# A change to a kernel

A Trainium2 kernel in Tile. Each change is traced through the code before it is run; then its result is given, and at the end why.

## The inputs

From the reference program:

~~~python
kernel_name = 'mk_gnn_ffn_d2_gnn_r32_a70c26'
~~~

The reference program's inputs, by name, type and shape:

~~~text
x: float32 [3125, 256]
src: int32 [50000]
dst: int32 [50000]
L0_gnn_W1_l: float32 [256, 256]
L0_gnn_b1: float32 [256]
L0_gnn_W1_r: float32 [256, 256]
L0_gnn_W2_l: float32 [256, 256]
L0_gnn_b2: float32 [256]
L0_gnn_W2_r: float32 [256, 256]
L0_gnn_W3: float32 [256, 256]
L0_gnn_b3: float32 [256]
L0_ffn_gate_w: float32 [256, 16]
L0_ffn_gate_b: float32 [16]
L0_ffn_w1: float32 [16, 256, 512]
L0_ffn_w2: float32 [16, 256, 512]
L0_ffn_w3: float32 [16, 512, 256]
L1_gnn_W_static: float32 [3, 64, 64]
L1_gnn_b_static: float32 [3, 64]
L1_gnn_W1: float32 [256, 128]
L1_gnn_b1: float32 [128]
L1_gnn_W2: float32 [128, 64]
L1_gnn_b2: float32 [64]
L1_gnn_W_aggr: float32 [256, 256]
L1_gnn_b_aggr: float32 [256]
L1_ffn_Wg: float32 [256, 8]
L1_ffn_bg: float32 [8]
L1_ffn_W1: float32 [8, 256, 512]
L1_ffn_b1: float32 [8, 512]
L1_ffn_W2: float32 [8, 512, 256]
L1_ffn_b2: float32 [8, 256]
~~~

## The kernel

This version passes the check below. Parts that the changes do not touch are left out, as marked.

~~~python
from contextlib import ExitStack
import concourse.bass as bass
import concourse.tile as tile
from concourse import mybir
from concourse.masks import make_identity
from concourse._compat import with_exitstack
F32 = mybir.dt.float32
F32R = mybir.dt.float32r
BF16 = mybir.dt.bfloat16
F16 = mybir.dt.float16
F8 = mybir.dt.float8e4
I32 = mybir.dt.int32
AF = mybir.ActivationFunctionType
OP = mybir.AluOpType
AX = mybir.AxisListType
P = 128
N = 3125
D = 256
KD = D // P
E = 50000
NT = (N + P - 1) // P
NP = NT * P
LAST = N - (NT - 1) * P
PW = 512
TPP = PW // P
PANELS = [(c, min(PW, NP - c)) for c in range(0, NP, PW)]
EP = 125
NCH = E // EP
G = 4
KG = 2
CD = 64
EW = E // EP
ER = 16
NR16 = (E - P) // ER + 1
WN = 4
NW = NP // WN
WT = (NW + P - 1) // P
GW = 8
NG = (N + WN * GW - 1) // (WN * GW)
NF = NT * WN
EPS = 1e-5
NE0 = 16
NE1 = 8
@with_exitstack
def kernel_body(ctx: ExitStack, tc: tile.TileContext, a, out: bass.AP):
    nc = tc.nc
    consts = ctx.enter_context(tc.tile_pool(name="consts", bufs=1))
# ... lines 48 to 58 stand in the diff
    nc.vector.tensor_copy(ident16, ident)
    identr = consts.tile([P, P], F32, name="identr")
    nc.vector.tensor_copy(identr.bitcast(F32R), ident)
    fold = consts.tile([P, CD], F32, name="fold")
    nc.vector.tensor_add(fold, ident[:, :CD], ident[:, CD:])
    eps = consts.tile([P, 1], F32, name="eps")
    nc.vector.memset(eps, EPS)
    iota = consts.tile([P, P], F32, name="iota")
    nc.gpsimd.iota(iota, pattern=[[1, P]], base=0, channel_multiplier=0, allow_small_or_imprecise_dtypes=True)
    def row_of(pool, name, n):
        t = pool.tile([P, n], F32, name=f"row_{name}")
        ap = a[name]
        nc.scalar.dma_start(t, bass.AP(tensor=ap.tensor, offset=ap.offset, ap=[[0, P], [1, n]]))
        return t
    def weight(pool, name, n):
        t = pool.tile([P, KD, n], F32, name=f"w_{name}")
        nc.scalar.dma_start(t, a[name].rearrange("(k p) n -> p k n", p=P))
        return t
    deg = keep.tile([P, NT], F32, name="deg")
    rdeg = keep.tile([P, NT], F32, name="rdeg")
    dinv = keep.tile([P, NT], F32, name="dinv")
    scores0 = keep.tile([P, NT, NE0], F32, name="scores0")
# ... lines 81 to 226 stand in the diff
                        )
                    o = (w0 + 4 * b) * WN
                    nc.scalar.activation(
                        at8[:, :, o : o + 4 * WN].rearrange("p k (w r) -> p w k r", r=WN),
# ... lines 231 to 237 stand in the diff
            gw = c.enter_context(tc.tile_pool(name="gw", bufs=3))
            si = gk.tile([EP, NCH], I32, name="si")
            di = gk.tile([EP, NCH], I32, name="di")
            nc.sync.dma_start(si, a["src"].rearrange("(p c) -> p c", p=EP))
            nc.scalar.dma_start(di, a["dst"].rearrange("(p c) -> p c", p=EP))
            zw = NP // 5
            zero = gk.tile([P, zw], F32, name="zero")
            nc.vector.memset(zero, 0.0)
            for t in range(NT):
                (nc.sync, nc.scalar)[t % 2].dma_start(
                    at[t * P : (t + 1) * P, :].rearrange("p (a z) -> p a z", z=zw),
                    zero[:, None, :].to_broadcast([P, NP // zw, zw]),
                )
            nc.sync.dma_start(at[NP : NP + 1, :].rearrange("o (a z) -> (o a) z", z=zw), zero[: NP // zw])
            hi = gk.tile([EP, NCH], F32, name="hi")
            lo = gk.tile([EP, NCH], F32, name="lo")
            key = gk.tile([EP, NCH], F32, name="key")
            nc.vector.tensor_copy(hi, si)
            nc.vector.tensor_copy(lo, di)
            nc.vector.scalar_tensor_tensor(key, hi, float(NP), lo, op0=OP.mult, op1=OP.add)
            nc.vector.tensor_single_scalar(si, di, 7, op=OP.arith_shift_right)
            nc.vector.tensor_single_scalar(di, di, P - 1, op=OP.bitwise_and)
            nc.vector.tensor_copy(hi, si)
            nc.vector.tensor_copy(lo, di)
            col = gk.tile([P, P], F32, name="col")
            nc.gpsimd.iota(col, pattern=[[1, P]], base=0, channel_multiplier=-1, allow_small_or_imprecise_dtypes=True)
            before = gk.tile([P, P], F32, name="before")
# ... lines 265 to 268 left out
            pdeg = ps_one("pdeg", [P, NT])
            for g in range(NCH // G):
# ... lines 271 to 289 left out
                count = gw.tile([EP, G], F32, name="count", bufs=4)
# ... lines 291 to 298 left out
                for q in range(G):
                    nc.gpsimd.indirect_dma_start(
                        out=at_flat,
                        out_offset=bass.IndirectOffsetOnAxis(ap=place[:, q : q + 1], axis=0),
                        in_=count[:, q : q + 1],
                        in_offset=None,
# ... lines 305 to 324 left out
    def normalize(dst, x, n):
        mv = work.tile([P, TPP, 2], F32, name="mv")
        st = work.tile([P, TPP, 6], F32, name="st")
        for i in range(n):
            nc.vector.bn_stats(st[:, i, :], x[:, i, :])
            nc.vector.bn_aggr(mv[:, i, :], st[:, i, :])
        rstd = work.tile([P, TPP], F32, name="rstd")
        nc.scalar.activation(rstd[:, :n], mv[:, :n, 1], AF.Sqrt, bias=eps)
        nc.vector.reciprocal(rstd[:, :n], rstd[:, :n])
        for i in range(n):
            nc.vector.tensor_scalar(
                dst[:, i, :], x[:, i, :], mv[:, i, 0:1], rstd[:, i : i + 1], op0=OP.subtract, op1=OP.mult
            )
    def transpose_tile(dst, src):
        pt = ps_one("pt", [P, KD, P])
        for k in range(KD):
            nc.tensor.transpose(pt[:, k, :], src[:, k * P : (k + 1) * P], ident)
        nc.scalar.copy(dst, pt)
    def tiles_of(c0, w):
        return range(c0 // P, (c0 + w) // P)
    def rows_in(ap, c0, w):
        return ap[c0 : c0 + w, :].rearrange("(t p) d -> p t d", p=P)
    def product(ps, lhs, rhs, start=True, stop=True):
        for k in range(KD):
            nc.tensor.matmul(ps, lhs[:, k, :], rhs[:, k, :], start=(start and k == 0), stop=(stop and k == KD - 1))
    def load_x(pool, c0, w):
        x = pool.tile([P, TPP, D], F32, name="xp")
        n, m = w // P, min(N - c0, w) // P
        if m < n:
            nc.vector.memset(x[:, m, :], 0.0)
            nc.sync.dma_start(x[:LAST, m, :], a["x"][(NT - 1) * P :, :])
        if m:
            nc.sync.dma_start(x[:, :m, :], rows_in(a["x"], c0, m * P))
        return x
    def split(hi, lo, rows):
        nc.gpsimd.tensor_copy(hi.bitcast(F32R), rows)
        nc.gpsimd.tensor_sub(lo.bitcast(F32R), rows, hi)
# ... lines 362 to 368 left out
    def panel_of(exact, loads, c0, w, three=False):
# ... lines 370 to 381 left out
    def panel_across(exact, loads, c0, w):
        for j0 in range(0, NT, 2):
            js = range(j0, min(j0 + 2, NT))
            pb = ps_wide("pb")
            if exact:
                row = loads.tile([P, TPP, 2 * P], F32, tag="load", name="row", bufs=2)
# ... lines 388 to 403 left out
            src, dst = pb[:, : len(js), :w], bt[:, : len(js), :w]
# ... lines 405 to 410 left out
    def top2(s, n, small):
        def first_max(v, i):
# ... lines 413 to 415 left out
            nc.vector.tensor_tensor(hit, v, m[:, :, None].to_broadcast([P, NT, n]), OP.is_equal)
            nc.vector.scalar_tensor_tensor(
                hit, hit, -float(P), iota[:, None, :n].to_broadcast([P, NT, n]), op0=OP.mult, op1=OP.add
            )
            at_ = small.tile([P, NT], F32, name=f"at{i}")
            nc.vector.tensor_reduce(at_, hit, AX.X, OP.min)
            nc.vector.tensor_scalar(at_, at_, float(P), None, op0=OP.add)
            oh = small.tile([P, NT, n], F32, name=f"oh{i}")
            nc.vector.tensor_tensor(
                oh,
                iota[:, None, :n].to_broadcast([P, NT, n]),
                at_[:, :, None].to_broadcast([P, NT, n]),
                OP.is_equal,
            )
            return m, oh
        m1, oh1 = first_max(s, 1)
        rest = small.tile([P, NT, n], F32, name="rest")
        nc.vector.scalar_tensor_tensor(rest, oh1, -3e38, s, op0=OP.mult, op1=OP.add)
        m2, oh2 = first_max(rest, 2)
        return m1, oh1, m2, oh2
    def scores(s, xT, t, w, bias, n):
        pg = ps_one("pg", [P, n])
        product(pg, xT, w)
        nc.vector.tensor_add(s[:, t, :], pg, bias)
    class First:
        def __init__(self, c):
            self.pool = lambda name, bufs: c.enter_context(tc.tile_pool(name=name, bufs=bufs))
# ... lines 443 to 478 stand in the diff
            mine = f.n.tile([P, TPP, D], F32, name="mine")
            nc.sync.dma_start(mine[:, : w // P, :], rows_in(mine_of, c0, w))
            pa = ps_wide("pa")
            for k, blk in panel_of(exact, loads, c0, w):
                for m in range(KD):
                    for i in range(2):
                        nc.tensor.matmul(
# ... lines 486 to 491 stand in the diff
            for t in tiles_of(c0, w):
                o = t * P - c0
                pl = ps_one("pl", [P, D])
                product(pl, agg[:, :, o : o + P], wl)
                h = f.h.tile([P, D], F32, name="h")
                nc.vector.tensor_add(h, mine[:, o // P, :], bl)
                nc.vector.scalar_tensor_tensor(h, pl, rdeg[:, t : t + 1], h, op0=OP.mult, op1=OP.add)
                nc.scalar.activation(h, h, AF.Relu)
# ... lines 500 to 574 stand in the diff
    ones = consts.tile([P, P], F32, name="ones")
    nc.vector.memset(ones, 1.0)
    pcol = consts.tile([P, 1], F32, name="pcol")
    nc.gpsimd.iota(pcol, pattern=[[1, 1]], base=0, channel_multiplier=1, allow_small_or_imprecise_dtypes=True)
    valid = consts.tile([P, 1], F32, name="valid")
    nc.vector.tensor_scalar(valid, pcol, float(LAST), None, op0=OP.is_lt)
    node1 = consts.tile([P, NT], F32, name="node1")
    nc.gpsimd.iota(node1, pattern=[[P, NT]], base=1, channel_multiplier=1, allow_small_or_imprecise_dtypes=True)
    spare = consts.tile([P, 1], F32, name="spare")
    nc.vector.tensor_scalar(spare, pcol, float(N + 1), None, op0=OP.add)
    def blocks_of(n_exp):
        return (2 * N + n_exp * (P - 1)) // P
    def route(small, ohs, gates, n_exp):
        nb = blocks_of(n_exp)
        both = small.tile([P, NT, n_exp], F32, name="both")
        for oh in ohs:
            nc.vector.tensor_scalar(oh[:, NT - 1, :], oh[:, NT - 1, :], valid, None, op0=OP.mult)
        nc.vector.tensor_add(both, ohs[0], ohs[1])
        w = NT * n_exp
        flat = both.rearrange("p t e -> p (t e)")
        pt = ps_one("prefix", [P, w])
        nc.tensor.matmul(pt, tri, flat, start=True, stop=True)
        rank = small.tile([P, NT, n_exp], F32, name="rank")
        nc.vector.tensor_copy(rank.rearrange("p t e -> p (t e)"), pt)
        pc = ps_one("totals", [P, w])
        nc.tensor.matmul(pc, ones, flat, start=True, stop=True)
# ... lines 601 to 625 left out
        first = small.tile([P, n_exp], F32, name="first")
        nc.vector.tensor_sub(first, ends, nblk)
        nc.vector.tensor_scalar(first, first, float(P), None, op0=OP.mult)
# ... lines 629 to 641 left out
        mine = keep.tile([n_exp, nb], F32, name=f"mine{n_exp}")
        nc.vector.tensor_scalar(mine, exp, pcol[:n_exp], None, op0=OP.is_equal)
        pi = ps_one("rows", [P, 2, nb])
        for c, oh in enumerate(ohs):
            at_ = small.tile([P, NT, n_exp], F32, name="at_", bufs=2)
# ... lines 647 to 659 left out
            for t in range(NT):
                row = small.tile([P, P], F32, name="row", bufs=3)
# ... lines 662 to 685 left out
    def resident(pool, name, w):
        n_exp, rows, n = w.shape
# ... lines 688 to 691 left out
    def experts(hids, wts, xnd, xb, n_exp, idx, gate, expi, w_in, b_in, w_out, act, b_out=None, stay=()):
# ... lines 693 to 701 left out
        def begin(b):
# ... lines 703 to 715 left out
            nc.gpsimd.indirect_dma_start(
                out=xg, out_offset=None, in_=xnd[:, :],
                in_offset=bass.IndirectOffsetOnAxis(ap=idx[:, b : b + 1], axis=0),
# ... lines 719 to 727 left out
        def hidden(b, weights, bi, xg):
            xT = hids.tile([P, KD, P], F32, name="xT")
# ... lines 730 to 741 left out
        def finish(b, hid, weights):
# ... lines 743 to 745 left out
            hT = hids.tile([P, n_hid, P], F32, name="hTs")
# ... lines 747 to 749 left out
            po = ps_one("pe", [P, D])
# ... lines 751 to 754 left out
            if b_out is not None:
                mine, bo = b_out
# ... lines 757 to 763 left out
        nb = blocks_of(n_exp)
        register(0)
        ahead = [begin(0), begin(1)]
# ... lines 767 to 778 left out
    with ExitStack() as c:
        small = c.enter_context(tc.tile_pool(name="small0", bufs=1))
        s = scores0
        red = small.tile([P, NT], F32, name="red")
        nc.vector.tensor_reduce(red, s, AX.X, OP.max)
        nc.vector.tensor_sub(s, s, red[:, :, None].to_broadcast([P, NT, NE0]))
        nc.scalar.activation(s, s, AF.Exp)
        nc.vector.tensor_reduce(red, s, AX.X, OP.add)
        nc.vector.reciprocal(red, red)
        nc.vector.tensor_mul(s, s, red[:, :, None].to_broadcast([P, NT, NE0]))
        m1, oh1, m2, oh2 = top2(s, NE0, small)
        nc.vector.tensor_add(red, m1, m2)
        nc.vector.reciprocal(red, red)
        nc.vector.tensor_mul(m1, m1, red)
        nc.vector.tensor_mul(m2, m2, red)
        idx, gate, expi, _ = route(small, [oh1, oh2], [m1, m2], NE0)
    with ExitStack() as c:
        hids = c.enter_context(tc.tile_pool(name="hids0", bufs=2))
        wts = c.enter_context(tc.tile_pool(name="wts0", bufs=3))
        def silu_gate(hid, ph, bi):
            nc.scalar.activation(hid, ph[:, 0, :], AF.Silu)
            nc.vector.tensor_mul(hid, hid, ph[:, 1, :])
        experts(
            hids, wts, xnd0, xb0, NE0, idx, gate, expi,
            [a["L0_ffn_w1"], a["L0_ffn_w2"]], None, a["L0_ffn_w3"], silu_gate, stay=[w1_all],
        )
    ffn0.close()
# ... lines 806 to 821 stand in the diff
            split(g0[:, t0 : t0 + n, 0, :], g0[:, t0 : t0 + n, 1, :], g[:, :n, :])
        def second_graph(exact):
            one = F32 if exact else F32R
            with ExitStack() as c:
                loads = c.enter_context(tc.tile_pool(name="loads1", bufs=3))
                cw = c.enter_context(tc.tile_pool(name="cw1", bufs=1))
                gw = c.enter_context(tc.tile_pool(name="gw1", bufs=2))
                ws = cw.tile([P, 3, CD], F32, name="ws")
                for i in range(2):
                    nc.scalar.dma_start(
                        ws[i * CD : (i + 1) * CD], a["L1_gnn_W_static"].rearrange("i p q -> p i q")
                    )
                bs = row_of(cw, "L1_gnn_b_static", 3 * CD)
                bs2 = cw.tile([CD, 1], F32, name="bs2")
                nc.scalar.dma_start(bs2, a["L1_gnn_b_static"][2:3, :].rearrange("i (p o) -> p (i o)", o=1))
                wd1 = weight(cw, "L1_gnn_W1", P)
                bd1 = cw.tile([P, 1], F32, name="bd1")
                nc.scalar.dma_start(bd1, a["L1_gnn_b1"].rearrange("(p o) -> p o", o=1))
                wd2 = cw.tile([P, CD], F32, name="wd2")
                nc.scalar.dma_start(wd2, a["L1_gnn_W2"])
                bd2 = cw.tile([CD, 1], F32, name="bd2")
                nc.scalar.dma_start(bd2, a["L1_gnn_b2"].rearrange("(p o) -> p o", o=1))
                wa = weight(cw, "L1_gnn_W_aggr", D)
                ba = row_of(cw, "L1_gnn_b_aggr", D)
                gw1 = weight(cw, "L1_ffn_Wg", NE1)
                gb1 = row_of(cw, "L1_ffn_bg", NE1)
                def dynamic(c0, w):
                    pe = ps_one("pe1", [P, PW])
                    for k in range(KD):
                        nc.tensor.matmul(
                            pe[:, :w], wd1[:, k, :], xT[:, k, c0 : c0 + w], start=(k == 0), stop=(k == KD - 1)
                        )
                    e1 = gw.tile([P, PW], F32, tag="wide", name="e1")
                    nc.scalar.activation(e1[:, :w], pe[:, :w], AF.Gelu, bias=bd1)
                    pw = ps_one("pew", [CD, PW])
                    nc.tensor.matmul(pw[:, :w], wd2, e1[:, :w], start=True, stop=True)
                    ew = gw.tile([CD, PW], F32, name="ew")
                    nc.vector.tensor_scalar(ew[:, :w], pw[:, :w], bd2, None, op0=OP.add)
                    pd = ps_one("pd", [P, PW])
                    for j, bt in panel_across(exact, loads, c0, w):
                        nc.tensor.matmul(
                            pd[:, :w], xc[:, j].rearrange("p i q -> p (i q)").bitcast(one), bt,
                            start=(j == 0), stop=(j == NT - 1),
                        )
                    both = gw.tile([P, PW], F32, tag="wide", name="both")
                    nc.scalar.copy(both[:, :w], pd[:, :w])
                    pf = ps_one("pf", [CD, PW])
                    nc.tensor.matmul(pf[:, :w], fold, both[:, :w], start=True, stop=True)
                    nc.vector.tensor_mul(xT[:CD, 0, c0 : c0 + w], ew[:, :w], pf[:, :w])
                def finish(c0, w):
                    n, t0 = w // P, c0 // P
                    x = xp.tile([P, TPP, D], F32, name="x")
                    nc.sync.dma_start(x[:, :n, :], rows_in(xb0, c0, w))
                    for i in range(n):
                        po = ps_one("po", [P, D])
                        product(po, xT[:, :, c0 + i * P : c0 + (i + 1) * P], wa)
# ... lines 878 to 884 stand in the diff
                        nT = gw.tile([P, KD, P], F32, name="nT")
                        transpose_tile(nT, rows[:, i, :])
                        scores(scores1, nT, t0 + i, gw1, gb1, NE1)
                g = g0
                for i in range(3):
                    nxt = g1 if i == 0 else g0
                    for c0, w in PANELS:
                        n, t0 = w // P, c0 // P
                        pc = ps_wide("pc")[:, 0, :]
                        for k, blk in panel_of(exact, loads, c0, w, True):
                            nc.tensor.matmul(
                                pc[:, :w], g[:, k].rearrange("p i q -> p (i q)").bitcast(one), blk,
                                start=(k == 0), stop=False,
                            )
                        for t in tiles_of(c0, w):
                            o = t * P - c0
                            nc.tensor.matmul(
                                pc[:, o : o + P], g[:, t].rearrange("p i q -> p (i q)").bitcast(one), identr.bitcast(one),
                                start=False, stop=(o + P == w),
                            )
                        gT = gw.tile([P, PW], F32, tag="wide", name="gT")
                        nc.scalar.copy(gT[:, :w], pc[:, :w])
                        if i < 2:
                            pw = ps_one("pw", [P, TPP, CD])
                            for o in range(n):
                                nc.tensor.matmul(
                                    pw[:, o, :], gT[:, o * P : (o + 1) * P], ws[:, i, :], start=True, stop=True
# ... lines 912 to 923 left out
                        else:
                            pw = ps_one("pwT", [CD, PW])
# ... lines 926 to 933 left out
                            v = gw.tile([CD, PW], F32, tag="wide", name="vT")
# ... lines 935 to 950 left out
    with ExitStack() as c:
        small = c.enter_context(tc.tile_pool(name="small1", bufs=1))
        _, oh1, _, oh2 = top2(scores1, NE1, small)
        idx, gate, expi, mine = route(small, [oh1, oh2], None, NE1)
    with ExitStack() as c:
        hids = c.enter_context(tc.tile_pool(name="hids1", bufs=2))
# ... lines 957 to 992 left out
~~~

## The check

Each version is built for the chip and then run in the instruction-level simulator with its race detector on. The run must end, and the outputs must be finite and agree with the reference within bounds. A version can fail by a data race, a semaphore race, a deadlock, NaN or inf, wrong values, a read of memory that it has not written, or a refusal by the build. The simulator fills memory that was never written with NaN and refuses most reads of bytes that still belong to an earlier tile. Tile gives a tile its slot at its first write; tiles of one tag take their slots in the order in which the code first writes them, while other ready work may be reordered; a deadlock over slots is found when the kernel is built. The race detector takes semaphore waits and drains, with what follows from them, as order. Queue order serves between TensorE's matmuls and transposes, except in the row-tile case below; on another engine it does not order a compute instruction's write after an earlier compute instruction's read, whatever the distance. It also counts as data races, when nothing orders them, two engines on one PSUM bank and 32-partition quadrant, reads included; two matmuls from different row tiles of one tiling mode into one bank and quadrant; and two Pool instructions in which different Q7 cores both read or both write the same 16 partitions, the cores being counted from each operand's start partition. A wait on an engine's compute instruction covers its earlier compute instructions. Most reads of SBUF or PSUM bytes last written under another tensor's name are refused, padding included.

## Change 1, to the kernel above

~~~diff
--- before.py
+++ after.py
@@ -48,11 +48,18 @@
     keep = ctx.enter_context(tc.tile_pool(name="keep", bufs=1))
     work = ctx.enter_context(tc.tile_pool(name="work", bufs=2))
     dram = ctx.enter_context(tc.tile_pool(name="dram", bufs=1, space=bass.MemoryType.DRAM))
-    psum = ctx.enter_context(tc.tile_pool(name="psum", bufs=1, space=bass.MemoryType.PSUM))
+    here = {}
+    def open_psum(c, wide):
+        here["psum"] = c.enter_context(tc.tile_pool(name=f"psum{wide}", bufs=1, space=bass.MemoryType.PSUM))
+        here["wide"] = wide
+    def open_rows(c):
+        here["rows"] = c.enter_context(tc.tile_pool(name="rows", bufs=2))
     def ps_wide(name):
-        return psum.tile([P, 2, PW], F32, tag="wide", name=name, bufs=2)
+        return here["psum"].tile([P, 2, PW], F32, tag="wide", name=name, bufs=here["wide"])
     def ps_one(name, shape):
-        return psum.tile(shape, F32, tag="one", name=name, bufs=4)
+        return here["psum"].tile(shape, F32, tag="one", name=name, bufs=4)
+    def rows_tile():
+        return here["rows"].tile([P, TPP, D], F32, name="rows")
     ident = consts.tile([P, P], F32, name="ident")
     make_identity(nc, ident)
     ident16 = consts.tile([P, P], BF16, name="ident16")
@@ -81,146 +88,122 @@
     scores1 = keep.tile([P, NT, NE1], F32, name="scores1")
     NR = NP + P
     xnd0, xnd1, xb0, xb1 = (dram.tile([NR, D], F32, name=n) for n in ("xnd0", "xnd1", "xb0", "xb1"))
-    behind = work.tile([P, TPP, D], F32, name="rows")[:, 0, :]
-    nc.vector.memset(behind, 0.0)
-    for t in (xnd0, xnd1, xb0, xb1):
-        nc.scalar.dma_start(t[NP:, :], behind)
     own = [dram.tile([NP, D], F32, name=f"own{i}") for i in range(2)]
     h1d = dram.tile([NT, P, 2, D], F32, name="h1d")
     at = dram.tile([NP + 1, NP], F32, name="at")
     graph = ctx.enter_context(ExitStack())
     gpool = graph.enter_context(tc.tile_pool(name="graph", bufs=1))
     at8 = gpool.tile([P, NT, NP], F8, name="at8")
-    def build_sorted(meanwhile):
+    def build_sorted(c):
         found = keep.tile([1, 1], F32, name="found")
-        sums = keep.tile([P, 2 * NG], F32, name="sums")
-        with ExitStack() as c:
-            gl = c.enter_context(tc.tile_pool(name="sl", bufs=1))
-            begin = c.enter_context(ExitStack())
-            gk = begin.enter_context(tc.tile_pool(name="sk", bufs=1))
-            flat = at8.rearrange("p k n -> p (k n)")
-            used = [0]
-            def room(shape, dtype, size=4):
-                n = 1
-                for d in shape[1:]:
-                    n *= d
-                t = flat[: shape[0], used[0] : used[0] + n * size].bitcast(dtype)
-                used[0] += n * size
-                if len(shape) == 3:
-                    t = t.rearrange("p (a b) -> p a b", b=shape[2])
-                return t
-            di = gk.tile([EP, EW], I32, name="sdi")
-            nc.scalar.dma_start(di, a["dst"].rearrange("(p c) -> p c", c=EW))
-            def iota_of(name, shape, pattern, base=0, mult=0, dtype=F32):
-                t = (gk if dtype is F32 else gl).tile(shape, dtype, name=name)
-                nc.gpsimd.iota(t, pattern=pattern, base=base, channel_multiplier=mult, allow_small_or_imprecise_dtypes=True)
-                return t
-            start = iota_of("start", [EP, WT * P], [[WN, WT * P]])
-            start_ = iota_of("start_", [P, WT], [[WN * P, WT]], mult=WN)
-            io_key = iota_of("io_key", [P, NF, 4], [[1, NF], [0, 4]], dtype=F16)
-            io_lo = iota_of("io_lo", [P, P, 4], [[1, P], [0, 4]], dtype=F16)
-            io_rel = iota_of("io_rel", [P, WN], [[1, WN]], dtype=F16)
-            ones16 = gk.tile([P, P], F16, name="ones16")
-            nc.vector.memset(ones16, 1.0)
-            first = gk.tile([EP, 1], F32, name="first")
-            nc.vector.tensor_copy(first, di[:, :1])
-            cmp = gk.tile([EP, WT * P], F16, name="cmp")
-            nc.vector.tensor_scalar(cmp, start, first, None, op0=OP.is_gt)
-            prow = ps_one("prow", [P, WT])
-            for i in range(WT):
-                nc.tensor.matmul(prow[:, i : i + 1], cmp[:, i * P : (i + 1) * P], ones16[:EP, :1], start=True, stop=True)
-            row = gk.tile([P, WT], F32, name="row0")
-            nc.vector.tensor_scalar(row, prow, -1.0, 0.0, op0=OP.add, op1=OP.max)
-            rowi = gk.tile([P, WT], I32, name="rowi")
-            nc.vector.tensor_copy(rowi, row)
-            wide = room([P, WT, EW], I32)
-            for i in range(WT):
-                nc.gpsimd.indirect_dma_start(
-                    out=wide[:, i, :], out_offset=None, in_=a["dst"].rearrange("(p c) -> p c", c=EW),
-                    in_offset=bass.IndirectOffsetOnAxis(ap=rowi[:, i : i + 1], axis=0),
-                )
-            less = gk.tile([P, WT, EW // ER], F32, name="less")
+        sums = scores1.rearrange("p t e -> p (t e)")[:, : 2 * NG]
+        gl = c.enter_context(tc.tile_pool(name="sl", bufs=1))
+        gk = c.enter_context(tc.tile_pool(name="sk", bufs=2))
+        gw = c.enter_context(tc.tile_pool(name="sw", bufs=3))
+        def iota_of(pool, name, shape, pattern, base=0, mult=0, dtype=F32):
+            t = pool.tile(shape, dtype, name=name)
+            nc.gpsimd.iota(t, pattern=pattern, base=base, channel_multiplier=mult, allow_small_or_imprecise_dtypes=True)
+            return t
+        flat = at8.rearrange("p k n -> p (k n)")
+        di = flat[:EP, : 4 * EW].bitcast(I32)
+        start = flat[:EP, 4 * EW : 4 * EW + 4 * WT * P].bitcast(F32)
+        cmp = flat[:EP, 4 * EW + 4 * WT * P :][:, : 2 * WT * P].bitcast(F16)
+        nc.scalar.dma_start(di, a["dst"].rearrange("(p c) -> p c", c=EW))
+        nc.gpsimd.iota(
+            start, pattern=[[WN, WT * P]], base=0, channel_multiplier=0, allow_small_or_imprecise_dtypes=True
+        )
+        start_ = iota_of(gl, "start_", [P, WT], [[WN * P, WT]], mult=WN)
+        ones16 = gl.tile([P, 1], F16, name="ones16")
+        nc.vector.memset(ones16, 1.0)
+        keys, los = (gl.tile([P, WT * P], F16, name=n) for n in ("keys", "los"))
+        first = gl.tile([EP, 1], F32, name="first")
+        nc.vector.tensor_copy(first, di[:, :1])
+        nc.vector.tensor_scalar(cmp, start, first, None, op0=OP.is_gt)
+        prow = ps_one("prow", [P, WT])
+        for i in range(WT):
+            nc.tensor.matmul(prow[:, i : i + 1], cmp[:, i * P : (i + 1) * P], ones16[:EP], start=True, stop=True)
+        row = gl.tile([P, WT], F32, name="row0")
+        nc.vector.tensor_scalar(row, prow, -1.0, 0.0, op0=OP.add, op1=OP.max)
+        rowi = gl.tile([P, WT], I32, name="rowi")
+        nc.vector.tensor_copy(rowi, row)
+        io_key = iota_of(gl, "io_key", [P, NF, 4], [[1, NF], [0, 4]], dtype=F16)
+        io_lo = iota_of(gl, "io_lo", [P, P, 4], [[1, P], [0, 4]], dtype=F16)
+        io_rel = iota_of(gl, "io_rel", [P, WN], [[1, WN]], dtype=F16)
+        def fetch(out_, name, width, index):
+            nc.gpsimd.indirect_dma_start(
+                out=out_, out_offset=None, in_=a[name].rearrange("(p c) -> p c", c=width),
+                in_offset=bass.IndirectOffsetOnAxis(ap=index, axis=0),
+            )
+        def prepare():
+            for i, (c0, w) in enumerate(PANELS):
+                wide = gk.tile([P, EW], I32, name="wide", bufs=1)
+                fetch(wide, "dst", EW, rowi[:, i : i + 1])
+                less = gk.tile([P, EW // ER], F32, name="less")
+                nc.vector.tensor_scalar(
+                    less, wide.rearrange("p (s r) -> p s r", r=ER)[:, :, 0], start_[:, i : i + 1], None, op0=OP.is_lt
+                )
+                sub = gk.tile([P, 1], F32, name="sub")
+                nc.vector.tensor_reduce(sub, less, AX.X, OP.add)
+                nc.vector.scalar_tensor_tensor(
+                    sub, row[:, i : i + 1], float(EW // ER), sub, op0=OP.mult, op1=OP.add
+                )
+                nc.vector.tensor_scalar(sub, sub, -1.0, 0.0, op0=OP.add, op1=OP.max)
+                subi = gk.tile([P, 1], I32, name="subi")
+                nc.vector.tensor_scalar(subi, sub, float(NR16 - 1), None, op0=OP.min)
+                near = gk.tile([P, 2, P], I32, name="near", bufs=1)
+                for j, name in enumerate(("dst", "src")):
+                    fetch(near[:, j, :], name, ER, subi)
+                yield
+                di, si = near[:, 0, :], near[:, 1, :]
+                dig = gk.tile([P, 3, P], F32, name="dig", bufs=1)
+                rel, key, lo = (dig[:, j, :] for j in range(3))
+                nc.vector.tensor_scalar(rel, di, start_[:, i : i + 1], None, op0=OP.subtract)
+                nc.vector.scalar_tensor_tensor(key, rel, 1.0 - WN, rel, op0=OP.add, op1=OP.mult)
+                nc.vector.tensor_scalar(key, key, 0.0, 1024.0, op0=OP.is_gt, op1=OP.mult)
+                nc.vector.tensor_scalar(rel, rel, 0.0, float(WN - 1), op0=OP.max, op1=OP.min)
+                nc.vector.tensor_add(rel, rel, key)
+                nc.vector.tensor_single_scalar(di, si, 7, op=OP.arith_shift_right)
+                nc.vector.scalar_tensor_tensor(key, di, float(WN), rel, op0=OP.mult, op1=OP.add)
+                nc.vector.tensor_single_scalar(si, si, P - 1, op=OP.bitwise_and)
+                nc.vector.tensor_copy(lo, si)
+                pd = ps_one("pgot", [P, 3, P])
+                for j in range(3):
+                    nc.tensor.transpose(pd[:, j, :], dig[:, j, :], ident)
+                relT = gk.tile([P, P], F16, name="relT", bufs=1)
+                for t, j in ((relT, 0), (keys[:, i * P : (i + 1) * P], 1), (los[:, i * P : (i + 1) * P], 2)):
+                    nc.scalar.copy(t, pd[:, j, :])
+                ohr = gk.tile([P, P, WN], F16, name="ohr", bufs=1)
+                nc.vector.tensor_tensor(
+                    ohr, io_rel[:, None, :].to_broadcast([P, P, WN]), relT[:, :, None].to_broadcast([P, P, WN]),
+                    OP.is_equal,
+                )
+                n, t0 = w // P, c0 // P
+                pdeg = ps_one("sdeg", [P, TPP])
+                for t in range(n):
+                    nc.tensor.matmul(
+                        pdeg[:, t : t + 1], ohr[:, t * P // WN : (t + 1) * P // WN, :].rearrange("p w r -> p (w r)"), ones16,
+                        start=True, stop=True,
+                    )
+                nc.vector.tensor_copy(deg[:, t0 : t0 + n], pdeg[:, :n])
+                degrees(t0, n)
+                yield
+        def onehot(t, io, at_, nb):
+            v = at_.rearrange("p (b c) -> p b c", c=4)
+            n = io.shape[1]
             nc.vector.tensor_tensor(
-                less, wide.rearrange("p w (s r) -> p w s r", r=ER)[:, :, :, 0],
-                start_[:, :, None].to_broadcast([P, WT, EW // ER]), OP.is_lt,
+                t, io[:, None, :, :].to_broadcast([P, nb, n, 4]), v[:, :, None, :].to_broadcast([P, nb, n, 4]),
+                OP.is_equal,
             )
-            sub = gk.tile([P, WT], F32, name="sub")
-            nc.vector.tensor_reduce(sub, less, AX.X, OP.add)
-            nc.vector.scalar_tensor_tensor(sub, row, float(EW // ER), sub, op0=OP.mult, op1=OP.add)
-            nc.vector.tensor_scalar(sub, sub, -1.0, 0.0, op0=OP.add, op1=OP.max)
-            subi = gk.tile([P, WT], I32, name="subi")
-            nc.vector.tensor_scalar(subi, sub, float(NR16 - 1), None, op0=OP.min)
-            near = room([P, WT, 2 * P], I32)
-            for i in range(WT):
-                nc.gpsimd.indirect_dma_start(
-                    out=near[:, i, :P], out_offset=None, in_=a["dst"].rearrange("(r c) -> r c", c=ER),
-                    in_offset=bass.IndirectOffsetOnAxis(ap=subi[:, i : i + 1], axis=0),
-                )
-                nc.gpsimd.indirect_dma_start(
-                    out=near[:, i, P:], out_offset=None, in_=a["src"].rearrange("(r c) -> r c", c=ER),
-                    in_offset=bass.IndirectOffsetOnAxis(ap=subi[:, i : i + 1], axis=0),
-                )
-            di, si = near[:, :, :P], near[:, :, P:]
-            shape = [P, WT, P]
-            rel = room(shape, F32)
-            nc.vector.tensor_tensor(rel, di, start_[:, :, None].to_broadcast(shape), OP.subtract)
-            off = room(shape, F32)
-            nc.vector.scalar_tensor_tensor(off, rel, 1.0 - WN, rel, op0=OP.add, op1=OP.mult)
-            nc.vector.tensor_scalar(off, off, 0.0, 1024.0, op0=OP.is_gt, op1=OP.mult)
-            nc.vector.tensor_scalar(rel, rel, 0.0, float(WN - 1), op0=OP.max, op1=OP.min)
-            nc.vector.tensor_add(rel, rel, off)
-            hi = room(shape, I32)
-            nc.vector.tensor_single_scalar(hi, si, 7, op=OP.arith_shift_right)
-            key = off
-            nc.vector.scalar_tensor_tensor(key, hi, float(WN), rel, op0=OP.mult, op1=OP.add)
-            nc.vector.tensor_single_scalar(hi, si, P - 1, op=OP.bitwise_and)
-            lo = room(shape, F32)
-            nc.vector.tensor_copy(lo, hi)
-            got = []
-            for i, t in enumerate((rel, key, lo)):
-                pd = ps_wide("pgot").rearrange("p a b -> p (a b)")
-                for j in range(WT):
-                    nc.tensor.transpose(pd[:, j * P : (j + 1) * P], t[:, j, :], ident)
-                g = gl.tile([P, WT * P], F16, name=f"got{i}")
-                (nc.scalar.copy if i == 1 else nc.vector.tensor_copy)(g, pd[:, : WT * P])
-                got.append(g)
-            rel, key, lo = got
-            def onehot(t, io, at_, nb):
-                v = at_.rearrange("p (b c) -> p b c", c=4)
-                n = io.shape[1]
-                nc.vector.tensor_tensor(
-                    t, io[:, None, :, :].to_broadcast([P, nb, n, 4]), v[:, :, None, :].to_broadcast([P, nb, n, 4]),
-                    OP.is_equal,
-                )
-            ohr = room([P, NW, WN], F16, 2)
-            nc.vector.tensor_tensor(
-                ohr, io_rel[:, None, :].to_broadcast([P, NW, WN]), rel[:, :NW, None].to_broadcast([P, NW, WN]), OP.is_equal
-            )
-            ohr_ = ohr.rearrange("p w r -> p (w r)")
-            pdeg = ps_one("sdeg", [P, NT])
-            for t in range(NT):
-                nc.tensor.matmul(pdeg[:, t : t + 1], ohr_[:, t * P : (t + 1) * P], ones16[:, :1], start=True, stop=True)
-            nc.vector.tensor_copy(deg, pdeg)
-            ones = gk.tile([P, P], F32, name="ones32")
-            nc.vector.memset(ones, 1.0)
-            ptot = ps_one("ptot", [P, NT])
-            nc.tensor.matmul(ptot, ones, deg, start=True, stop=True)
-            total = gk.tile([1, 1], F32, name="total")
-            nc.vector.tensor_reduce(total, ptot[:1, :], AX.X, OP.add)
-            nc.vector.tensor_scalar(found, total, float(E), None, op0=OP.is_equal)
-            begin.close()
-            meanwhile()
-            gw = c.enter_context(tc.tile_pool(name="sw", bufs=3))
+        def count():
             nc.gpsimd.memset(at8[:, :, NG * GW * WN :], 0.0)
-            banks = [t[:, b, :] for t in (ps_wide("pcount"), ps_wide("pcount")) for b in range(2)]
             for g in range(NG):
                 w0 = g * GW
                 ohk = gw.tile([P, 2, NF, 4], F16, name="ohk")
-                onehot(ohk, io_key, key[:, w0 : w0 + GW], 2)
+                onehot(ohk, io_key, keys[:, w0 : w0 + GW], 2)
                 ohl = gw.tile([P, 2, P, 4], F16, name="ohl")
-                onehot(ohl, io_lo, lo[:, w0 : w0 + GW], 2)
+                onehot(ohl, io_lo, los[:, w0 : w0 + GW], 2)
                 for b in range(2):
-                    pw = banks[(2 * g + b) % 4]
+                    pw = here["psum"].tile([P, PW], F32, name="pcount", bufs=2)
                     for w in range(4):
                         nc.tensor.matmul(
                             pw[:, w * NF : (w + 1) * NF], ohl[:, b, :, w], ohk[:, b, :, w], start=True, stop=True
@@ -231,7 +214,8 @@
                         pw[:, : 4 * NF].rearrange("p (w k r) -> p w k r", w=4, r=WN),
                         AF.Copy, accum_out=sums[:, 2 * g + b : 2 * g + b + 1], saturate=True,
                     )
-        return found, sums
+                yield
+        return prepare(), count(), found, sums
     def build_graph():
         with ExitStack() as c:
             gk = c.enter_context(tc.tile_pool(name="gk", bufs=1))
@@ -443,36 +427,38 @@
             self.rows = self.pool("rows0", NT + 1)
             self.xp = self.pool("xp", 2)
             self.n = self.pool("n0", 2)
-            self.w1r = weight(self.pool("cwn", 1), "L0_gnn_W1_r", D)
-        def more(self):
-            cw = self.cw = self.pool("cw0", 1)
             self.h = self.pool("h0", 2)
-            self.w1l = weight(cw, "L0_gnn_W1_l", D)
-            self.w2l, self.w2r = weight(cw, "L0_gnn_W2_l", D), weight(cw, "L0_gnn_W2_r", D)
-            self.w3 = weight(cw, "L0_gnn_W3", D)
-            self.b1, self.b2, self.b3 = (row_of(cw, f"L0_gnn_b{i}", D) for i in (1, 2, 3))
+        def weights1(self, c):
+            cw = c.enter_context(tc.tile_pool(name="cw1", bufs=1))
+            self.w1r = weight(cw, "L0_gnn_W1_r", D)
+            self.w1l, self.w2r = weight(cw, "L0_gnn_W1_l", D), weight(cw, "L0_gnn_W2_r", D)
+            self.b1 = row_of(cw, "L0_gnn_b1", D)
+        def weights2(self, c):
+            cw = c.enter_context(tc.tile_pool(name="cw2", bufs=1))
+            self.w2l, self.w3 = weight(cw, "L0_gnn_W2_l", D), weight(cw, "L0_gnn_W3", D)
+            self.b2, self.b3 = (row_of(cw, f"L0_gnn_b{i}", D) for i in (2, 3))
             self.gw = weight(cw, "L0_ffn_gate_w", NE0)
             self.gb = row_of(cw, "L0_ffn_gate_b", NE0)
         def split_rows(self):
             return self.rows.tile([P, 2, D], F32, name="hl")
-    def norms0(f):
-        parts = []
+    def norms0(f, parts):
         for c0, w in PANELS:
-            x = load_x(f.xp, c0, w)
-            rows = work.tile([P, TPP, D], F32, name="rows")
-            normalize(rows, x, w // P)
+            rows = load_x(f.xp, c0, w)
+            normalize(rows, rows, w // P)
             mine = f.n.tile([P, TPP, D], F32, name="mine")
             for i in range(w // P):
                 hl = f.split_rows()
-                split(hl[:, 0, :], hl[:, 1, :], rows[:, i, :])
+                nc.scalar.copy(hl[:, 0, :].bitcast(F32R), rows[:, i, :])
+                nc.gpsimd.tensor_sub(hl[:, 1, :].bitcast(F32R), rows[:, i, :], hl[:, 0, :])
                 parts.append(hl)
                 xT = f.n.tile([P, KD, P], F32, name="xT")
                 transpose_tile(xT, rows[:, i, :])
                 pr = ps_one("pr", [P, D])
                 product(pr, xT, f.w1r)
                 nc.scalar.copy(mine[:, i, :], pr)
-            nc.sync.dma_start(rows_in(own[0], c0, w), mine[:, : w // P, :])
-        return parts
+                if i == w // P - 1:
+                    nc.sync.dma_start(rows_in(own[0], c0, w), mine[:, : w // P, :])
+                yield
     def sage(f, exact, loads, parts, wl, bl, mine_of, done):
         one = F32 if exact else F32R
         for c0, w in PANELS:
@@ -486,6 +472,7 @@
                             pa[:, m, :w], parts[k][:, i, m * P : (m + 1) * P].bitcast(one), blk,
                             start=(k == 0 and i == 0), stop=(k == NT - 1 and i == 1),
                         )
+                yield None
             agg = f.h.tile([P, KD, PW], F32, name="agg", bufs=1)
             nc.vector.tensor_copy(agg[:, 0, :w], pa[:, 0, :w])
             nc.scalar.copy(agg[:, 1, :w], pa[:, 1, :w])
@@ -500,75 +487,131 @@
                 hT = f.h.tile([P, KD, P], F32, name="hT")
                 transpose_tile(hT, h)
                 done(t, o // P, h, hT)
+                yield None
             yield c0, w
-    def degrees():
-        nc.vector.tensor_scalar(rdeg, deg, 1.0, None, op0=OP.max)
-        nc.vector.reciprocal(rdeg, rdeg)
-        nc.vector.tensor_scalar(dinv, deg, 1.0, 1e-12, op0=OP.add, op1=OP.max)
-        nc.scalar.activation(dinv, dinv, AF.Sqrt)
-        nc.vector.reciprocal(dinv, dinv)
-    def convolutions(f, exact, parts):
-        with ExitStack() as c:
-            loads = c.enter_context(tc.tile_pool(name="loads0", bufs=3))
-            degrees()
-            mine2 = []
-            def done1(t, i, h, hT):
-                hl = f.h.tile([P, 2, D], F32, name="hl1")
-                split(hl[:, 0, :], hl[:, 1, :], h)
-                nc.sync.dma_start(h1d[t], hl)
-                pr = ps_one("pr", [P, D])
-                product(pr, hT, f.w2r)
-                if i == 0:
-                    mine2.append(f.h.tile([P, TPP, D], F32, name="mine2", bufs=1))
-                nc.scalar.copy(mine2[-1][:, i, :], pr)
-            for c0, w in sage(f, exact, loads, parts, f.w1l, f.b1, own[0], done1):
+    def degrees(t0, n):
+        d, r, i = (t[:, t0 : t0 + n] for t in (deg, rdeg, dinv))
+        nc.vector.tensor_scalar(r, d, 1.0, None, op0=OP.max)
+        nc.vector.reciprocal(r, r)
+        nc.vector.tensor_scalar(i, d, 1.0, 1e-12, op0=OP.add, op1=OP.max)
+        nc.scalar.activation(i, i, AF.Sqrt)
+        nc.vector.reciprocal(i, i)
+    def convolution1(f, exact, loads, parts):
+        mine2 = []
+        def done1(t, i, h, hT):
+            hl = f.h.tile([P, 2, D], F32, name="hl1")
+            split(hl[:, 0, :], hl[:, 1, :], h)
+            nc.sync.dma_start(h1d[t], hl)
+            pr = ps_one("pr", [P, D])
+            product(pr, hT, f.w2r)
+            if i == 0:
+                mine2.append(f.xp.tile([P, TPP, D], F32, name="xp"))
+            nc.scalar.copy(mine2[-1][:, i, :], pr)
+        for panel in sage(f, exact, loads, parts, f.w1l, f.b1, own[0], done1):
+            if panel:
+                c0, w = panel
                 nc.sync.dma_start(rows_in(own[1], c0, w), mine2[-1][:, : w // P, :])
-            parts = []
-            for t in range(NT):
-                parts.append(f.split_rows())
-                nc.sync.dma_start(parts[t], h1d[t])
-            xs = []
-            def done2(t, i, h, hT):
-                if i == 0:
-                    xs.append(load_x(f.xp, t * P, min(PW, NP - t * P)))
-                x = xs[-1]
-                po = ps_one("po", [P, D])
-                product(po, hT, f.w3)
-                nc.vector.tensor_add(x[:, i, :], x[:, i, :], f.b3)
-                nc.vector.tensor_add(x[:, i, :], x[:, i, :], po)
-            for c0, w in sage(f, exact, loads, parts, f.w2l, f.b2, own[1], done2):
-                n = w // P
-                nc.sync.dma_start(rows_in(xb0, c0, w), xs[-1][:, :n, :])
-                rows = work.tile([P, TPP, D], F32, name="rows")
-                normalize(rows, xs[-1], n)
-                nc.sync.dma_start(rows_in(xnd0, c0, w), rows[:, :n, :])
-                for i in range(n):
-                    xT = f.n.tile([P, KD, P], F32, name="xT")
-                    transpose_tile(xT, rows[:, i, :])
-                    scores(scores0, xT, c0 // P + i, f.gw, f.gb, NE0)
+            yield panel
+    def convolution2(f, exact, loads):
+        parts = []
+        for t in range(NT):
+            parts.append(f.split_rows())
+            nc.sync.dma_start(parts[t], h1d[t])
+        xs = []
+        def done2(t, i, h, hT):
+            if i == 0:
+                xs.append(load_x(f.xp, t * P, min(PW, NP - t * P)))
+            x = xs[-1]
+            po = ps_one("po", [P, D])
+            product(po, hT, f.w3)
+            nc.vector.tensor_add(x[:, i, :], x[:, i, :], f.b3)
+            nc.vector.tensor_add(x[:, i, :], x[:, i, :], po)
+        for panel in sage(f, exact, loads, parts, f.w2l, f.b2, own[1], done2):
+            if not panel:
+                continue
+            c0, w = panel
+            n = w // P
+            nc.sync.dma_start(rows_in(xb0, c0, w), xs[-1][:, :n, :])
+            rows = rows_tile()
+            normalize(rows, xs[-1], n)
+            nc.sync.dma_start(rows_in(xnd0, c0, w), rows[:, :n, :])
+            for i in range(n):
+                xT = f.n.tile([P, KD, P], F32, name="xT")
+                transpose_tile(xT, rows[:, i, :])
+                scores(scores0, xT, c0 // P + i, f.gw, f.gb, NE0)
+    def steps(generator, n):
+        for _ in range(n):
+            if next(generator, True) is True:
+                break
     flag = keep.tile([1, 1], I32, name="flag")
     with ExitStack() as c:
         f = First(c)
-        parts = []
-        found, sums = build_sorted(lambda: parts.extend(norms0(f)))
-        top = f.n.tile([P, 1], F32, name="top")
-        nc.vector.tensor_reduce(top, sums, AX.X, OP.max)
-        ptop = ps_one("ptop", [1, P])
-        nc.tensor.transpose(ptop, top, ident)
-        top1 = f.n.tile([1, 1], F32, name="top1")
-        nc.vector.tensor_reduce(top1, ptop, AX.X, OP.max)
-        nc.vector.tensor_scalar(top1, top1, 15.0, None, op0=OP.is_le)
-        nc.vector.tensor_tensor(flag, top1, found, OP.mult)
-        f.more()
-        convolutions(f, False, parts)
+        with ExitStack() as c1:
+            open_psum(c1, 1)
+            f.weights1(c1)
+            loads = c1.enter_context(tc.tile_pool(name="loads0", bufs=3))
+            prepared, counted, found, sums = build_sorted(c1)
+            parts = []
+            norms, sage1 = norms0(f, parts), convolution1(f, False, loads, parts)
+            steps(prepared, 1)
+            steps(norms, 8)
+            steps(prepared, 2)
+            for _ in range(NT - 8):
+                steps(norms, 1)
+                steps(counted, 1)
+            steps(prepared, 2)
+            per = PW // (WN * GW)
+            ahead = NT - 8
+            for i, (c0, w) in enumerate(PANELS):
+                steps(counted, per * (i + 1) - ahead)
+                ahead = max(ahead, per * (i + 1))
+                if i:
+                    steps(prepared, 2)
+                todo = NT + w // P + 1
+                for j in range(todo):
+                    steps(sage1, 1)
+                    until = per * (i + 1) + per * (j + 1) // todo
+                    steps(counted, until - ahead)
+                    ahead = max(ahead, until)
+            ones = f.n.tile([P, P], F32, name="xT")
+            nc.vector.memset(ones, 1.0)
+            ptot = ps_one("ptot", [P, NT])
+            nc.tensor.matmul(ptot, ones, deg, start=True, stop=True)
+            total = f.n.tile([1, 1], F32, name="total")
+            nc.vector.tensor_reduce(total, ptot[:1, :], AX.X, OP.add)
+            nc.vector.tensor_scalar(found, total, float(E), None, op0=OP.is_equal)
+            top = f.n.tile([P, 1], F32, name="top")
+            nc.vector.tensor_reduce(top, sums, AX.X, OP.max)
+            ptop = ps_one("ptop", [1, P])
+            nc.tensor.transpose(ptop, top, ident)
+            top1 = f.n.tile([1, 1], F32, name="top1")
+            nc.vector.tensor_reduce(top1, ptop, AX.X, OP.max)
+            nc.vector.tensor_scalar(top1, top1, 15.0, None, op0=OP.is_le)
+            nc.vector.tensor_tensor(flag, top1, found, OP.mult)
+        open_psum(ctx, 2)
+        with ExitStack() as c1:
+            open_rows(c1)
+            behind = rows_tile()[:, 0, :]
+            nc.vector.memset(behind, 0.0)
+            for t in (xnd0, xnd1, xb0, xb1):
+                nc.scalar.dma_start(t[NP:, :], behind)
+            f.weights2(c1)
+            convolution2(f, False, c1.enter_context(tc.tile_pool(name="loads0", bufs=3)))
     sorted_ = nc.values_load(flag, min_val=0, max_val=1)
     with tc.If(sorted_ == 0):
         build_graph()
+        degrees(0, NT)
         with ExitStack() as c:
             f = First(c)
-            parts = norms0(f)
-            f.more()
-            convolutions(f, True, parts)
+            open_rows(c)
+            f.weights1(c)
+            f.weights2(c)
+            loads = c.enter_context(tc.tile_pool(name="loads0", bufs=3))
+            parts = []
+            steps(norms0(f, parts), NT)
+            for _ in convolution1(f, True, loads, parts):
+                pass
+            convolution2(f, True, loads)
     tri = consts.tile([P, P], F32, name="tri")
     nc.gpsimd.iota(tri, pattern=[[1, P]], base=0, channel_multiplier=-1, allow_small_or_imprecise_dtypes=True)
     nc.vector.tensor_scalar(tri, tri, 0.0, None, op0=OP.is_gt)
@@ -806,16 +849,17 @@
     with ExitStack() as c:
         gp = c.enter_context(tc.tile_pool(name="gp", bufs=1))
         xp = c.enter_context(tc.tile_pool(name="xp1", bufs=2))
+        open_rows(c)
         xT = gp.tile([P, KD, NP], F32, name="xT")
         g0, g1, xc = (gp.tile([P, NT, 2, CD], F32, name=n) for n in ("g0", "g1", "xc"))
         for c0, w in PANELS:
             n, t0 = w // P, c0 // P
             x = xp.tile([P, TPP, D], F32, name="x")
             nc.sync.dma_start(x[:, :n, :], rows_in(xb0, c0, w))
-            rows = work.tile([P, TPP, D], F32, name="rows")
+            rows = rows_tile()
             normalize(rows, x, n)
             split(xc[:, t0 : t0 + n, 0, :], xc[:, t0 : t0 + n, 1, :], rows[:, :n, :CD])
-            g = work.tile([P, TPP, CD], F32, name="g")
+            g = xp.tile([P, TPP, CD], F32, name="g")
             for i in range(n):
                 transpose_tile(xT[:, :, c0 + i * P : c0 + (i + 1) * P], rows[:, i, :])
                 nc.vector.tensor_scalar(g[:, i, :], rows[:, i, :CD], dinv[:, t0 + i : t0 + i + 1], None, op0=OP.mult)
@@ -878,7 +922,7 @@
                         nc.vector.tensor_add(x[:, i, :], x[:, i, :], ba)
                         nc.vector.tensor_add(x[:, i, :], x[:, i, :], po)
                     nc.sync.dma_start(rows_in(xb1, c0, w), x[:, :n, :])
-                    rows = work.tile([P, TPP, D], F32, name="rows")
+                    rows = rows_tile()
                     normalize(rows, x, n)
                     nc.sync.dma_start(rows_in(xnd1, c0, w), rows[:, :n, :])
                     for i in range(n):
~~~

### Trace

1. The hunks, in diff order:
   - PSUM: `psum` becomes `here["psum"]`, with tags "wide" (1 or 2 slots) and "one" (4 slots). `rows` moves to its own pool.
   - `build_sorted` becomes two generators, `prepare` and `count`. `di`, `start` and `cmp` become views of `at8`. `sums` becomes a view of `scores1`. `keys` and `los` are [P, 896] F16 tiles in pool "sl", and a new PSUM tag `pcount` has 2 slots.
   - The `count` loop reads `keys` and `los` and yields per group.
   - `First` splits its weights into `weights1` and `weights2`.
   - `norms0` is a generator that normalises in place and rounds on ScalarE.
   - `sage` yields inside its loops, `degrees` takes a range, and the convolutions split in two.
   - The driver interleaves the generators with `steps`. The fallback `If` calls `degrees(0, NT)`.
   - Layer 1 uses `rows_tile` and takes `g` from `xp1`.

2. PSUM. A bank is 2 KiB per partition and there are 8, as the Trainium skill's PSUM page states. With `open_psum(c1, 1)`: wide is 1 slot × 2 banks = 2, "one" is 4 slots, `pcount` is 2 slots of [P, 512] F32. That is 2 + 4 + 2 = 8. With `open_psum(ctx, 2)`, after c1 has closed: 4 + 4 = 8. Both fit. `pgot` is [P, 3, 128] F32, 1536 bytes, one bank. `pw` uses 4·NF = 400 columns, also one bank.

3. Constants. NT = 25, NP = 3200, NW = 800, WT = 7, NF = 100, NG = (3125 + 31) // 32 = 98. PANELS has 7 entries, six of 512 and one of 128, so `rowi[:, i : i + 1]` stays within WT columns. `sums` takes 2·98 = 196 of the 200 columns of `scores1`. Each is written by `accum_out` with b in 0..1 and g in 0..97 before `top` reduces them. Closed, provided all 98 groups are emitted: the per-panel limit reaches 112 in the last trip, and `steps` stops at exhaustion.

4. Views in `at8`. Bytes 0..1599 hold `di`, 1600..5183 `start`, 5184..6975 `cmp`, all inside the 80000-byte row. Their readers (`first`, the compare, the `prow` matmuls) come earlier in code than the `count` writes to `at8`, and Tile tracks the one tile they share. `at8` is then rewritten under the same name: each group's activation covers 16 columns per b, so 98 groups cover 0..3135 and the memset covers 3136..3199. No leftover byte is read.

5. `prepare`, by hand. The first `yield` follows the `near` fetches of panel i. The second follows the copies into `keys[:, i * P : (i + 1) * P]` and `los[...]` and the degrees. Each panel thus takes two steps, and its `keys` columns appear only in the second.

6. The driver's first part:
   - `steps(prepared, 1)` emits panel 0's fetches.
   - `steps(norms, 8)` emits eight row tiles.
   - `steps(prepared, 2)` emits panel 0's second half, writing `keys` and `los` 0..127, then panel 1's fetches.
   - `for _ in range(NT - 8)` makes 17 trips, each with `steps(norms, 1)` and `steps(counted, 1)`.
   - Only then does the next `steps(prepared, 2)` emit panel 1's second half, writing columns 128..255.

7. Does any of those 17 count steps need panel 1? `count` runs its memset and group 0 on the first `next`, stopping at the `yield` that ends the group's loop body. Trip 1 is g = 0, reading `keys[:, 0:8]`. Trip 8 is g = 7, reading 56..63. Trip 16 is g = 15, reading 120..127, the last written columns. Trip 17 is g = 16: w0 = 128, so `onehot(ohk, io_key, keys[:, w0 : w0 + GW], 2)` reads 128..135, and the `los` read does likewise. One panel holds `per = PW // (WN * GW)` = 512 // 32 = 16 groups, yet 17 are emitted.

8. Could something else have filled columns 128..135? `keys` and `los` are new tiles in "sl". The printed lines contain no memset of them, and their only writers are the `nc.scalar.copy(t, pd[:, j, :])` copies of panel i. Panel 1's copies stand later in code than group 16's read, so Tile's tracking sees a read first and the later write as a write after read. Reordering cannot put the write ahead. `steps` does not skip the trip either: `next` returns None, which is not True. The read therefore finds bytes that no instruction has written.

9. What follows from it. If the read were let through, NaN would compare unequal to every iota value, the one-hots would be zero, and `at8` columns 512..543 would hold no edges. `found` rests on `deg`, which comes from `ohr` rather than `keys`, and the zero one-hots would add nothing to `sums`, so the fallback would not be chosen on this account. The outputs would then be wrong and finite. The read itself comes first.

10. Later trips. At i = 0, `steps(counted, 16 - 17)` is an empty range. Panel 1's second half precedes the remaining groups, and the limit `per * (i + 1) + per * (j + 1) // todo` ends at 32, so g goes to 31 and stays within panel 1. At i = 1, `steps(prepared, 2)` writes 256..383 before groups 32 and up. Later panels follow the same pattern. Only group 16 is early.

11. The other places:
    - `norms0` normalises in place: `bn_stats` for each slice precedes its rewrite, and Tile orders them.
    - `mine2` takes "xp" slots once the norms are done.
    - `xnd0`'s spare rows are still zeroed from `behind`, before any gather.
    - `norms0`'s ScalarE copy and GpSimd subtraction touch SBUF only, which is legal.
    - SBUF: `at8` 80000 B and the 26 `hl` slots 53248 B dominate. The load pool's tiles are among the left-out lines, so no total can be formed.

12. Weighing. The one certain fault on every schedule is group 16 of `count` reading `keys` and `los` 128..135 before panel 1 writes them. It is met before any wrong result could be compared. The forecast is a read of never-written memory, with finite wrong values as the next likeliest form.

Verdict before the run: it reads memory that it has not written, or goes out of bounds (chance of passing: 4 in 100).

### Result

The version read memory that it had not written, or went out of bounds.

~~~text
RuntimeError: Attempt to read data for sbuf tensor keys_144 (id: 26) accessed memory that's uninitialized
~~~

## Trying a fix

Step 7 found it: the 17th trip emits group 16, whose read of `keys[:, 128:136]` precedes panel 1's copies. That is the uninitialized `keys_144` of the message. The trips must stop at the 16 groups panel 0 holds; moving one norms step ahead of the loop supplies that.

~~~diff
--- before.py
+++ after.py
@@ -555,12 +555,12 @@
             norms, sage1 = norms0(f, parts), convolution1(f, False, loads, parts)
             steps(prepared, 1)
-            steps(norms, 8)
+            per = PW // (WN * GW)
+            steps(norms, NT - per)
             steps(prepared, 2)
-            for _ in range(NT - 8):
+            for _ in range(per):
                 steps(norms, 1)
                 steps(counted, 1)
             steps(prepared, 2)
-            per = PW // (WN * GW)
-            ahead = NT - 8
+            ahead = per
             for i, (c0, w) in enumerate(PANELS):
                 steps(counted, per * (i + 1) - ahead)
~~~

Nine norms steps and 16 trips still make 25 row tiles, and groups 0 to 15 read columns 0..127 only. Panel 1 is then prepared before group 16; each later panel is likewise one ahead, and `sage1` finds its groups and degrees emitted. No tile or slot is added, so space is unchanged. The remaining risk is a second fault hidden by the early stop, such as a race or a value slip in left-out lines; it weighs less than the closed order. Chance of passing: 77 in 100.

The patched version passed the check.

The run confirms the new order in the simulator; the patched version was not run on a chip. The patch cures the fault: no `counted` step now passes panel 0 before panel 1's second half. It gives up one of the 17 norms and count pairings. "The trips must stop at the 16 groups" is too strong: a 17th could stay if panel 1's second half were emitted before it. The printed lines show no second place to mend.

## Why change 1 failed

The deciding rule is the check's refusal of unwritten bytes, applied to the order in which the code emits the generators' steps: Tile does not move a read behind a write that stands later. In the earlier kernel all of `key` and `lo` was filled before the count loop.

A chip could be harmed: `count` never repeats group 16, so `at8` columns 512..543 would come from whatever bytes lay in `keys` and `los`. Where `found` is 1, the fallback would hide this only if some entry of `sums` were above 15, which clears `flag` (not run).

The trace in hindsight. Steps 7 and 8 decided it, and both hold. Step 9's account of NaN one-hots and finite wrong outputs was not run. The SBUF total in step 11 stayed open because of left-out lines; the build reached the simulator, so space was not the first failure. Step 10's claim that only group 16 is early agrees with the patched version, which puts that one group behind panel 1's copies and leaves the later limits as they were.

To carry over. When a producer and a consumer become generators advanced by hand, count how many items each producer step covers and check that no consumer step runs past it before the next producer step.
